# A change to a kernel

A Trainium2 kernel in Tile. Each change is traced through the code before it is run; then its result is given, and at the end why.

## The inputs

From the reference program:

~~~python
kernel_name = 'mk_seq_postln_d2_jaxref_r4_9bc4da'
~~~

The reference program's inputs, by name, type and shape:

~~~text
L0_attn_data: float32 [4, 1024, 1024]
L0_attn_weight: float32 [1024, 1024]
L0_attn_mask: int32 [1024, 1024]
L0_ffn_weight: float32 [1024, 1024]
L0_ffn_bias: float32 [1024]
L0_ffn_lora_A: float32 [3, 16, 1024]
L0_ffn_lora_B: float32 [3, 1024, 16]
L0_ffn_lora_start_indices: int32 [4]
L1_attn_Win: float32 [128, 1024]
L1_attn_bin: float32 [128]
L1_attn_ln1_w: float32 [4, 128]
L1_attn_ln1_b: float32 [4, 128]
L1_attn_phz_re: float32 [4, 128]
L1_attn_phz_im: float32 [4, 128]
L1_attn_lc_re: float32 [4, 128]
L1_attn_lc_im: float32 [4, 128]
L1_attn_sc_lin: float32 [4, 128]
L1_attn_ln2_w: float32 [4, 128]
L1_attn_ln2_b: float32 [4, 128]
L1_attn_W1: float32 [4, 512, 128]
L1_attn_b1: float32 [4, 512]
L1_attn_W2: float32 [4, 128, 512]
L1_attn_b2: float32 [4, 128]
L1_attn_lnl_w: float32 [128]
L1_attn_lnl_b: float32 [128]
L1_attn_Wout: float32 [1024, 128]
L1_attn_bout: float32 [1024]
L1_ffn_W: float32 [1024, 1024]
L1_ffn_b: float32 [1024]
L1_ffn_A: float32 [8, 16, 1024]
L1_ffn_B: float32 [8, 1024, 16]
L1_ffn_router_W: float32 [8, 1024]
L1_ffn_router_b: float32 [8]
~~~

## The kernel

This version passes the check below. Parts that the changes do not touch are left out, as marked.

~~~python
from contextlib import ExitStack
import concourse.bass as bass
import concourse.tile as tile
from concourse import mybir
from concourse._compat import with_exitstack
from concourse.bass import ds
from concourse.masks import make_identity
F32 = mybir.dt.float32
I32 = mybir.dt.int32
AF = mybir.ActivationFunctionType
ALU = mybir.AluOpType
AX = mybir.AxisListType
PSUM = bass.MemoryType.PSUM
P = 128
NB = 4
S = 1024
D = 1024
NT = NB * S // P
TB = S // P
KC = D // P
HF = 512
BLK = 32
N_LORA, R0 = 3, 16
N_EXP, R1 = 8, 16
LORA_SCALE0 = 1.0
LORA_SCALE1 = 2.0
Q_START, Q_STOP = 179, S - 1
DEPTH, DIM, DFF = 4, 128, 512
FC = DFF // P
EPS = 1e-5
U = 512
NU = NB * S // U
_NAMES = ["ln1_w", "ln1_b", "phz_re", "phz_im", "lc_re", "lc_im", "sc_lin", "ln2_w", "ln2_b", "b2"]
COL = {n: i * DEPTH for i, n in enumerate(_NAMES)}
# ... lines 35 to 38 left out
NCOL = COL["bin"] + 3
@with_exitstack
def block_kernel(
# ... lines 42 to 56 left out
    wout_d: bass.AP,
    bout_d: bass.AP,
    w3_d: bass.AP,
    bias3_d: bass.AP,
    a3_d: bass.AP,
    b3_d: bass.AP,
    rw_d: bass.AP,
    rb_d: bass.AP,
    out_d: bass.AP,
):
    nc = tc.nc
    V, A, G, T = nc.vector, nc.scalar, nc.gpsimd, nc.tensor
    NR0 = N_LORA * R0
    NR1 = N_EXP * R1
    const = ctx.enter_context(tc.tile_pool(name="const", bufs=1))
    small = ctx.enter_context(tc.tile_pool(name="small", bufs=2))
    sb = ctx.enter_context(tc.tile_pool(name="sb", bufs=1))
    def dram(name, shape):
        return tc.dram_tile(shape, F32, name=name)
    a0_s = dram("a0_s", [KC, P, KC, P])
    a1_s = dram("a1_s", [KC, P, D])
    a3_s = dram("a3_s", [KC, P, D])
    lo_s = [dram(f"lo{i}_s", [P, D]) for i in range(4)]
    win_s = dram("win_s", [P, KC, DIM])
    wout_s = dram("wout_s", [P, D])
    bias3_s = dram("bias3_s", [1, D])
# ... lines 83 to 88 stand in the diff
    ones = const.tile([P, P], F32, name="ones")
    G.memset(ones, 1.0)
    cen = const.tile([P, P], F32, name="cen")
    V.tensor_scalar(cen, ident, -1.0 / DIM, None, ALU.add)
    avg_d = const.tile([P, 32], F32, name="avg_d")
    G.memset(avg_d, 1.0 / D)
    avg_c = const.tile([P, 32], F32, name="avg_c")
    G.memset(avg_c, 1.0 / DIM)
    eps = const.tile([P, 1], F32, name="eps")
    G.memset(eps, EPS)
    par = const.tile([P, NCOL], F32, name="par")
    nc.sync.dma_start(par, par_d)
    def col(name, i=0):
        return par[:, COL[name] + i : COL[name] + i + 1]
    def cols(name, n=DEPTH):
        return par[:, COL[name] : COL[name] + n]
    rad = const.tile([P, DEPTH], F32, name="rad")
    g1i = const.tile([P, DEPTH], F32, name="g1i")
    g2i = const.tile([P, DEPTH], F32, name="g2i")
    b1c = const.tile([P, DEPTH * FC], F32, name="b1c")
    b2c = const.tile([P, DEPTH], F32, name="b2c")
    binc = const.tile([P, 1], F32, name="binc")
    bias1c = const.tile([P, KC], F32, name="bias1c")
    boutc = const.tile([P, KC], F32, name="boutc")
    csc = const.tile([P, DEPTH, P], F32, name="csc")
    sel = const.tile([NR0, NB], F32, name="sel")
    own = const.tile([P, N_EXP], F32, name="own")
    rw = const.tile([P, KC, N_EXP], F32, name="rw")
    rb = const.tile([P, N_EXP], F32, name="rb")
    def big(name, shape, tag, bufs):
        return sb.tile(shape, F32, name=name, tag=tag, bufs=bufs)
    def half_tile(name):
        return big(name, [P, U], "act", 16)
    def c4(name):
        return big(name, [P, D], "c4", 3)
    def w1_tile(c):
        return big(f"w1_{c}", [P, D], "w1", 8)
    def w3_tile(c):
        return big(f"w3_{c}", [P, D], "w3", 8)
    def z4_tile():
        return big("z4", [P, D], "z4", 2)
    def centre_rows(w, n, out=None):
        out = w if out is None else out
        rs = small.tile([P, 1], F32, name="crow", tag="crow", bufs=4)
        k = w.shape[0]
        A.activation(w, w, AF.Identity, accum_out=rs[:k])
        V.tensor_scalar(rs[:k], rs[:k], 1.0 / n, None, ALU.mult)
        V.tensor_scalar(out, w, rs[:k], None, ALU.subtract)
    def rstd_rows(pool, sums, n, avg, tag):
        seg = n // 4
        ps = pool.tile([P, S // 4], F32, name="var", tag=tag)
        for j in range(4):
            T.matmul(
                ps[ds(32 * j, 32), :seg], lhsT=avg, rhs=sums[:, ds(j * seg, seg)],
                start=True, stop=True, tile_position=(0, 32 * j),
            )
        sd = small.tile([P, S // 4], F32, name="sd", tag=tag, bufs=1)
        A.activation(sd[:, :seg], ps[:, :seg], AF.Sqrt, bias=eps)
        V.reciprocal(sd[:, :seg], sd[:, :seg])
        return sd, seg
    def spread(dst, sd, seg):
        for j in range(4):
            G.partition_broadcast(
# ... lines 152 to 161 stand in the diff
            G.memset(blocks[ds(i * BLK, BLK), ds(i * BLK, BLK)], 1.0)
        def load_xT(g):
            xs = []
            for c in range(KC):
                x = big("xT", [P, U // P, P], "xT", KC)
                nc.sync.dma_start(
                    x, xT_d[ds(g * (U // P), U // P), :, c, :].rearrange("t p n -> p t n")
                )
                xs.append(x.rearrange("p t n -> p (t n)"))
            return xs
        xT = []
        for c in range(KC):
            mk = sb.tile([P, D], I32, name="mk", tag="c4", bufs=3)
            nc.sync.dma_start(mk, mask_d[ds(c * P, P), :])
            w = w3_tile(c)
            nc.sync.dma_start(w, w0_d[ds(c * P, P), :])
            x = big("xT", [P, U // P, P], "xT", KC)
            nc.sync.dma_start(x, xT_d[ds(0, U // P), :, c, :].rearrange("t p n -> p t n"))
# ... lines 180 to 186 stand in the diff
            w3d = w.rearrange("p (n j) -> p n j", j=BLK)
            V.tensor_tensor(w3d, w3d, keep.to_broadcast([P, D // BLK, BLK]), ALU.mult)
            V.tensor_tensor(w[:, ds(c * P, P)], w[:, ds(c * P, P)], ident, ALU.add)
            centre_rows(w, D)
            nc.sync.dma_start(
                a0_s[:, :, c, :].rearrange("o p n -> p o n"),
                w.rearrange("p (o n) -> p o n", n=P),
            )
            w0.append(w)
        first = [psm.tile([P, U], F32, name="first", tag="first") for _ in range(6)]
        for c in range(KC):
            for o in range(6):
                T.matmul(
# ... lines 200 to 206 stand in the diff
            A.copy(z, ps)
            if o == 0:
                A.activation(ssum, ps, AF.Square)
            else:
                sq = big("sq", [P, U], "sq", 2)
                A.activation(sq, ps, AF.Square)
# ... lines 213 to 427 stand in the diff
            tc.add_manual_dep(
                ins.ins, last_pe[0].ins.name,
                mybir.DependencyInfo(
                    mybir.DependencyClass.NoSync, mybir.DependencyReason.DATA
                ),
                reason="dense order",
            )
        last_pe[0] = ins
    def product(lhs, rhs, n):
        ps = mmp.tile([P, U], F32, name="mm", tag="mm")
        for c in range(n):
            ins = T.matmul(ps, lhsT=lhs(c), rhs=rhs(c), start=(c == 0), stop=(c == n - 1))
            if c == 0:
                in_turn(ins)
        return ps
    def norm_rows(ssum):
        rs = big("rs", [P, U], "rs", 3)
        sd, seg = rstd_rows(stp, ssum, U, avg_d, "sd")
        spread(rs, sd, seg)
        return rs
    def stage0(g):
        if g == 0:
            ssum, z = ssum0, z1
            xs, todo = xT, (6, 7)
        else:
            xs, todo = load_xT(g), range(KC)
            ssum, z = big("ssum", [P, U], "ssum", 2), []
        for o in todo:
            if g < 2:
                w = lambda c: w0[c][:, ds(o * P, P)]
            else:
                wo = big("a0", [P, KC, P], "a0", 2)
                nc.sync.dma_start(wo, a0_s[o])
# ... lines 461 to 467 stand in the diff
        V.tensor_scalar(b[:n, :], b[:n, :], gate, None, ALU.mult)
        for c in range(KC):
            for j in range(2):
                ps = product(
                    lambda _: aT[:n, ds(c * P, P)], lambda _: b[:n, ds(j * HF, HF)], 1
                )
                V.tensor_tensor(
                    ws[c][:, ds(j * HF, HF)], ws[c][:, ds(j * HF, HF)], ps, ALU.add
                )
    def load_w(tile_of, src):
        ws = []
        for c in range(KC):
            w = tile_of(c)
            nc.sync.dma_start(w, src[c])
            ws.append(w)
        return ws
    def finish_ln(z, ssum, bias):
        rs = norm_rows(ssum)
        for c in range(KC):
            V.scalar_tensor_tensor(z[c], z[c], bias[:, c : c + 1], rs, ALU.add, ALU.mult)
    def square_in(c, z, bias, ssum):
        b = bias[:, c : c + 1]
        if c == 0:
            A.activation(ssum, z, AF.Square, bias=b)
        else:
            sq = big("sq", [P, U], "sq", 2)
            A.activation(sq, z, AF.Square, bias=b)
            V.tensor_tensor(ssum, ssum, sq, ALU.add)
    def stage1(g, z, rs, w1, h):
        ssum, z2 = big("ssum", [P, U], "ssum", 2), []
        for o in range(KC):
            ps = product(lambda c: w1[c][:, ds(o * P, P)], lambda c: z[c], KC)
            y = half_tile("z2")
            V.tensor_tensor(y, ps, rs, ALU.mult)
            square_in(o, y, bias1c, ssum)
            z2.append(y)
        finish_ln(z2, ssum, bias1c)
        win = c4("win")
        nc.sync.dma_start(win, win_s.rearrange("p c n -> p (c n)"))
        for c in range(KC):
            nc.sync.dma_start(x2_s[g][c], z2[c])
        ps = product(lambda c: win[:, ds(c * DIM, DIM)], lambda c: z2[c], KC)
        A.activation(h[:, ds((g % 2) * U, U)], ps, AF.Identity, bias=binc)
    def leave(g, h):
        wo = c4("wout")
        nc.sync.dma_start(wo, wout_s)
        ssum, z = big("ssum", [P, U], "ssum", 2), []
        for o in range(KC):
            xr = big("x2r", [P, U], "x2r", 2)
            nc.sync.dma_start(xr, x2_s[g][o])
            ps = product(
                lambda _: wo[:, ds(o * P, P)], lambda _: h[:, ds((g % 2) * U, U)], 1
            )
            y = half_tile("x3")
            V.tensor_tensor(y, ps, xr, ALU.add)
# ... lines 523 to 538 stand in the diff
        lg = stp.tile([P, N_EXP], F32, name="lg", tag="sd")
        for c in range(KC):
            qr = small.tile([P, P], F32, name="qr", tag="qr")
            V.tensor_scalar(qr, ones, q[:, c : c + 1], None, ALU.mult)
            T.matmul(lg, lhsT=qr, rhs=rw[:, c, :], start=(c == 0), stop=(c == KC - 1))
        e = small.tile([P, N_EXP], F32, name="e", tag="e")
        V.tensor_tensor(e, lg, rb, ALU.add)
        mx = small.tile([P, 1], F32, name="mx", tag="mx")
        V.tensor_reduce(mx, e, AX.X, ALU.max)
        V.tensor_scalar(e, e, mx, None, ALU.subtract)
        A.activation(e, e, AF.Exp)
        tot = small.tile([P, 1], F32, name="tot", tag="tot")
        V.tensor_reduce(tot, e, AX.X, ALU.add)
        V.reciprocal(tot, tot)
        V.tensor_tensor(e, e, own, ALU.mult)
        mine = small.tile([P, 1], F32, name="mine", tag="mine")
        V.tensor_reduce(mine, e, AX.X, ALU.add)
# ... lines 556 to 562 stand in the diff
            z = z4_tile()
            st = small.tile([P, 2], F32, name="st4", tag="st4", bufs=4)
            for j in range(2):
                js = ds(j * HF, HF)
                ps = product(
                    lambda c: xs[c][:, ds(t * P, P)], lambda c: w3[c][:, js], KC
                )
                V.tensor_tensor(z[:, js], ps, bias[:, js], ALU.add)
                sq = big("sq", [P, U], "sq", 2)
                A.activation(sq, z[:, js], AF.Square, accum_out=st[:, j : j + 1])
            r = small.tile([P, 1], F32, name="r4", tag="r4", bufs=4)
            V.tensor_scalar(st[:, 1:2], st[:, 1:2], 1.0 / D, EPS, ALU.mult, ALU.add)
            A.activation(r, st[:, 0:1], AF.Sqrt, bias=st[:, 1:2], scale=1.0 / D)
            V.reciprocal(r, r)
            V.tensor_scalar(z, z, r, None, ALU.mult)
            nc.sync.dma_start(out_d[ds(g * U + t * P, P), :], z)
    def channel_rs(h):
        sq = big("csq", [P, S], "t", 3)
        A.activation(sq, h, AF.Square)
        sd, seg = rstd_rows(stp, sq, S, avg_c, "sc")
        rs = big("crs", [P, S], "t", 3)
        spread(rs, sd, seg)
        return rs
    def sequence(h):
        for l in range(DEPTH):
            ct, sn = big("ct", [P, S], "ct", 1), big("sn", [P, S], "sn", 1)
            nc.sync.dma_start(ct, ct_s[l])
            nc.sync.dma_start(sn, sn_s[l])
            mw = big("mw", [P, 2 * DFF], "mw", 1)
            nc.sync.dma_start(mw, mw_s[l])
            y = channel_rs(h)
            V.tensor_tensor(y, h, y, ALU.mult)
            A.activation(y, y, AF.Silu, bias=col("ln1_b", l), scale=col("ln1_w", l))
            u = big("u", [P, S], "t", 3)
            decay = rad[:, l : l + 1].to_broadcast([P, S])
            V.tensor_tensor(u, ct, y, ALU.mult)
            V.tensor_tensor_scan(u, decay, u, g1i[:, l : l + 1], ALU.mult, ALU.add)
            V.tensor_tensor(y, sn, y, ALU.mult)
            V.tensor_tensor_scan(y, decay, y, g2i[:, l : l + 1], ALU.mult, ALU.add)
            V.tensor_tensor(u, ct, u, ALU.mult)
            V.tensor_tensor(y, sn, y, ALU.mult)
            V.tensor_tensor(u, u, y, ALU.add)
            for j in range(2):
                js = ds(j * HF, HF)
                cv = ap2.tile([P, HF], F32, name="cv", tag="a")
                T.matmul(cv, lhsT=csc[:, l, :], rhs=u[:, js], start=True, stop=True)
                V.tensor_tensor(h[:, js], h[:, js], cv, ALU.add)
            y = channel_rs(h)
            V.tensor_tensor(y, h, y, ALU.mult)
            for j in range(2):
                js = ds(j * HF, HF)
                o2 = accp.tile([P, HF], F32, name="o2", tag="o2")
                for f in range(FC):
                    a = ap2.tile([P, HF], F32, name="a_ps", tag="a")
                    T.matmul(a, lhsT=mw[:, ds(f * P, P)], rhs=y[:, js], start=True, stop=True)
                    s = big("a_sb", [P, HF], "a_sb", 3)
                    A.activation(s, a, AF.Silu, bias=b1c[:, l * FC + f : l * FC + f + 1])
                    T.matmul(
                        o2, lhsT=mw[:, ds(DFF + f * DIM, DIM)], rhs=s,
                        start=(f == 0), stop=(f == FC - 1),
                    )
                V.scalar_tensor_tensor(
                    h[:, js], o2, b2c[:, l : l + 1], h[:, js], ALU.add, ALU.add
# ... lines 626 to 653 stand in the diff
    def chunked(w):
        return w.reshape(w.shape[0], KC, P).transpose(2, 1, 0)
    x = g["L0_attn_data"].reshape(NB * S, D)
    p = {k[len("L1_attn_"):]: v for k, v in g.items() if k.startswith("L1_attn_")}
    par = [p[n].T for n in _NAMES]
    par.append(p["b1"].reshape(DEPTH * FC, P).T)
    par += [p[n].reshape(DIM, 1) for n in ("bin", "lnl_w", "lnl_b")]
    arrays = {
        "x": x,
        "xT": x.reshape(NT, P, KC, P).transpose(0, 3, 2, 1),
        "w0": g["L0_attn_weight"].T,
        "mask": g["L0_attn_mask"].T,
        "w1": g["L0_ffn_weight"].T,
        "bias1": g["L0_ffn_bias"].reshape(1, D),
        "a1": chunked(g["L0_ffn_lora_A"].reshape(N_LORA * R0, D)),
        "b1": g["L0_ffn_lora_B"].transpose(0, 2, 1).reshape(N_LORA * R0, D),
        "starts": g["L0_ffn_lora_start_indices"].reshape(1, 4),
        "win": chunked(p["Win"]),
        "par": np.concatenate(par, axis=1),
        "mw1": p["W1"].transpose(0, 2, 1),
        "mw2": p["W2"].reshape(DEPTH, DIM, FC, P).transpose(0, 3, 2, 1),
        "wout": p["Wout"].T,
        "bout": p["bout"].reshape(1, D),
        "w3": g["L1_ffn_W"].T,
        "bias3": g["L1_ffn_b"].reshape(1, D),
        "a3": chunked(g["L1_ffn_A"].reshape(N_EXP * R1, D)),
# ... lines 680 to 684 left out
def kernel(**inputs):
# ... lines 686 to 689 left out
    args = [
        nc.dram_tensor(n, a.shape, mybir.dt.from_np(a.dtype), kind="ExternalInput").ap()
        for n, a in arrays.items()
    ]
    args.append(nc.dram_tensor("out_0_dram", (NB * S, D), F32, kind="ExternalOutput").ap())
# ... lines 695 to 698 left out
~~~

## The check

Each version is built for the chip and then run in the instruction-level simulator with its race detector on. The run must end, and the outputs must be finite and agree with the reference within bounds. A version can fail by a data race, a semaphore race, a deadlock, NaN or inf, wrong values, a read of memory that it has not written, or a refusal by the build. The simulator fills memory that was never written with NaN and refuses most reads of bytes that still belong to an earlier tile. Tile gives a tile its slot at its first write; tiles of one tag take their slots in the order in which the code first writes them, while other ready work may be reordered; a deadlock over slots is found when the kernel is built.

## Change 1, to the kernel above

~~~diff
--- before.py
+++ after.py
@@ -83,6 +83,7 @@
     mw_s = [dram(f"mw{l}_s", [P, 2 * DFF]) for l in range(DEPTH)]
     ct_s = [dram(f"ct{l}_s", [P, S]) for l in range(DEPTH)]
     sn_s = [dram(f"sn{l}_s", [P, S]) for l in range(DEPTH)]
+    x3_s = [[dram(f"x3_{g}_{c}_s", [P, U]) for c in range(KC)] for g in range(NU)]
     x2_s = [[dram(f"x2_{g}_{c}_s", [P, U]) for c in range(KC)] for g in range(NU)]
     ident = const.tile([P, P], F32, name="ident")
     make_identity(nc, ident)
@@ -152,10 +153,8 @@
                 dst[:, ds(j * seg, seg)], sd[32 * j : 32 * j + 1, :seg], channels=P
             )
     w0 = []
-    with (
-        tc.tile_pool(name="ps_0", bufs=2, space=PSUM) as ps0,
-        tc.tile_pool(name="ps_m", bufs=6, space=PSUM) as psm,
-    ):
+    stp = ctx.enter_context(tc.tile_pool(name="ps_st", bufs=1, space=PSUM))
+    with tc.tile_pool(name="ps_m", bufs=6, space=PSUM) as psm:
         blocks = const.tile([P, P], F32, name="blocks")
         G.memset(blocks, 0.0)
         for i in range(P // BLK):
@@ -180,7 +179,7 @@
             xT.append(x.rearrange("p t n -> p (t n)"))
             rows = small.tile([P, D // BLK], F32, name="rows", tag="rows")
             V.tensor_reduce(rows, mk.rearrange("p (n j) -> p n j", j=BLK), AX.X, ALU.add)
-            sums = ps0.tile([P, D // BLK], F32, name="sums", tag="ps0")
+            sums = stp.tile([P, D // BLK], F32, name="sums", tag=("sd", "sc")[c % 2])
             T.matmul(sums, lhsT=blocks, rhs=rows, start=True, stop=True)
             keep = small.tile([P, D // BLK, 1], F32, name="keep", tag="keep")
             V.tensor_scalar(keep.rearrange("p n j -> p (n j)"), sums, 0.0, None, ALU.is_gt)
@@ -200,7 +199,6 @@
                     first[o], lhsT=w0[c][:, ds(o * P, P)], rhs=xT[c],
                     start=(c == 0), stop=(c == KC - 1),
                 )
-        prepare = lambda: None
         ssum0 = big("ssum", [P, U], "ssum", 2)
         def evict0(o, ps, ssum):
             z = half_tile("z1")
@@ -213,215 +211,34 @@
                 V.tensor_tensor(ssum, ssum, sq, ALU.add)
             return z
         z1 = [evict0(o, first[o], ssum0) for o in range(6)]
-        def prep_weight(dst, tile_of, src):
-            ws = []
-            for c in range(KC):
-                w = tile_of(c)
-                nc.sync.dma_start(w, src[ds(c * P, P), :])
-                V.tensor_tensor(w[:, ds(c * P, P)], w[:, ds(c * P, P)], ident, ALU.add)
-                centre_rows(w, D)
-                nc.sync.dma_start(dst[c], w)
-                ws.append(w)
-            return ws
-        w1 = prep_weight(a1_s, w1_tile, w1_d)
-        def prep_lora(a_d, b_d, ka, kb, n):
-            at = c4("at_raw")
-            a = at[:, : KC * n].rearrange("p (c n) -> p c n", n=n)
-            nc.sync.dma_start(a, a_d)
-            aT = c4("aT")
-            for g in range(2):
-                tp = ps0.tile([P, HF], F32, name="aTp", tag="ps0")
-                for c in range(4):
-                    T.transpose(tp[:n, ds(c * P, P)], a[:, 4 * g + c, :], ident)
-                A.copy(aT[:n, ds(g * HF, HF)], tp[:n, :])
-            nc.sync.dma_start(lo_s[ka][:n, :], aT[:n, :])
-            b = c4("b_raw")
-            nc.sync.dma_start(b[:n, :], b_d)
-            centre_rows(b[:n, :], D)
-            nc.sync.dma_start(lo_s[kb][:n, :], b[:n, :])
-        prep_lora(a1_d, b1_d, 0, 1, NR0)
-        starts = small.tile([NR0, 4], I32, name="starts", bufs=1)
-        nc.sync.dma_start(starts, start_d.partition_broadcast(NR0))
-        startf = small.tile([NR0, 4], F32, name="startf", bufs=1)
-        V.tensor_copy(startf, starts)
-        need = small.tile([NR0, 1], F32, name="need", bufs=1)
-        G.memset(need, 2.0)
-        for n in range(1, N_LORA):
-            G.affine_select(
-                out=need, in_=need, compare_op=ALU.is_ge, fill=2.0 + n,
-                base=n * R0 - 1, pattern=[[0, 1]], channel_multiplier=-1,
-            )
-        for b in range(NB):
-            le = small.tile([NR0, 4], F32, name="le")
-            V.tensor_scalar(le, startf, float(b), None, ALU.is_le)
-            cnt = small.tile([NR0, 1], F32, name="cnt")
-            V.tensor_reduce(cnt, le, AX.X, ALU.add)
-            V.tensor_scalar(
-                sel[:, b : b + 1], cnt, need, LORA_SCALE0, ALU.is_equal, ALU.mult
-            )
-        braw = small.tile([2 * KC, P], F32, name="braw", bufs=1)
-        nc.sync.dma_start(braw[:KC, :], bias1_d.rearrange("o (c p) -> (o c) p", p=P))
-        nc.sync.dma_start(braw[KC:, :], bout_d.rearrange("o (c p) -> (o c) p", p=P))
-        btp = ps0.tile([P, 2 * KC], F32, name="btp", tag="ps0")
-        T.transpose(btp, braw, ident[: 2 * KC, : 2 * KC])
-        bcol = small.tile([P, 2 * KC], F32, name="bcol", bufs=1)
-        V.tensor_copy(bcol, btp)
-        def centre_cols(dst, src):
-            tot = ps0.tile([P, KC], F32, name="tot", tag="ps0")
-            T.matmul(tot, lhsT=ones, rhs=src, start=True, stop=True)
-            m = small.tile([P, 1], F32, name="mcol")
-            V.tensor_reduce(m, tot, AX.X, ALU.add)
-            V.tensor_scalar(m, m, 1.0 / D, None, ALU.mult)
-            V.tensor_scalar(dst, src, m, None, ALU.subtract)
-        centre_cols(bias1c, bcol[:, :KC])
-        win = c4("win_raw")
-        win3 = win.rearrange("p (c n) -> p c n", n=DIM)
-        nc.sync.dma_start(win3, win_d)
-        wr = small.tile([P, KC, 1], F32, name="wr", bufs=1)
-        V.tensor_reduce(wr.rearrange("p c o -> p (c o)"), win3, AX.X, ALU.add)
-        V.tensor_scalar(wr, wr, 1.0 / DIM, None, ALU.mult)
-        V.tensor_tensor(win3, win3, wr.to_broadcast([P, KC, DIM]), ALU.subtract)
-        nc.sync.dma_start(win_s, win3)
-        for dst, src, n in ((binc, cols("bin", 1), 1), (b2c, cols("b2"), DEPTH)):
-            cp = ps0.tile([P, DEPTH], F32, name="cp", tag="ps0")
-            T.matmul(cp[:, :n], lhsT=cen, rhs=src, start=True, stop=True)
-            V.tensor_copy(dst, cp[:, :n])
-        for l in range(DEPTH):
-            V.tensor_scalar(csc[:, l, :], cen, col("sc_lin", l), None, ALU.mult)
-            mw = c4("mw_raw")
-            nc.sync.dma_start(mw[:, :DFF], mw1_d[l])
-            bp = ps0.tile([P, FC], F32, name="bp", tag="ps0")
-            for f in range(FC):
-                T.matmul(
-                    bp[:, f : f + 1], lhsT=mw[:, ds(f * P, P)], rhs=col("ln2_b", l),
-                    start=True, stop=True,
-                )
-            V.tensor_tensor(
-                b1c[:, ds(l * FC, FC)], par[:, ds(COL["b1"] + l * FC, FC)], bp, ALU.add
-            )
-            V.tensor_scalar(mw[:, :DFF], mw[:, :DFF], col("ln2_w", l), None, ALU.mult)
-            m2 = mw[:, DFF:].rearrange("p (f n) -> p f n", n=DIM)
-            nc.sync.dma_start(m2, mw2_d[l])
-            mr = small.tile([P, FC, 1], F32, name="mr")
-            V.tensor_reduce(mr.rearrange("p f o -> p (f o)"), m2, AX.X, ALU.add)
-            V.tensor_scalar(mr, mr, 1.0 / DIM, None, ALU.mult)
-            V.tensor_tensor(m2, m2, mr.to_broadcast([P, FC, DIM]), ALU.subtract)
-            nc.sync.dma_start(mw_s[l], mw)
-        wo = c4("wout_raw")
-        nc.sync.dma_start(wo, wout_d)
-        op = ps0.tile([P, KC], F32, name="op", tag="ps0")
-        for c in range(KC):
-            T.matmul(
-                op[:, c : c + 1], lhsT=wo[:, ds(c * P, P)], rhs=col("lnl_b"),
-                start=True, stop=True,
-            )
-        V.tensor_tensor(bcol[:, KC:], bcol[:, KC:], op, ALU.add)
-        centre_cols(boutc, bcol[:, KC:])
-        V.tensor_scalar(wo, wo, col("lnl_w"), None, ALU.mult)
-        centre_rows(wo, D)
-        nc.sync.dma_start(wout_s, wo)
-        NLV = 10
-        pc = small.tile([P, NLV, DEPTH], F32, name="pc", bufs=1)
-        ps = small.tile([P, NLV, DEPTH], F32, name="ps", bufs=1)
-        def new(tag, bufs=None):
-            return small.tile([P, DEPTH], F32, name=tag, tag=tag, bufs=bufs)
-        re, im = cols("phz_re"), cols("phz_im")
-        m, t0, t1 = new("m", 1), new("t0"), new("t1")
-        V.tensor_scalar(t0, re, -1.0, None, ALU.mult)
-        V.tensor_tensor(m, re, t0, ALU.max)
-        V.tensor_tensor(m, m, im, ALU.max)
-        V.tensor_scalar(t1, im, -1.0, None, ALU.mult)
-        V.tensor_tensor(m, m, t1, ALU.max)
-        ms, a, b = new("ms", 1), new("a", 1), new("b", 1)
-        V.tensor_scalar(ms, m, 1e-30, None, ALU.max)
-        V.reciprocal(ms, ms)
-        V.tensor_tensor(a, re, ms, ALU.mult)
-        V.tensor_tensor(b, im, ms, ALU.mult)
-        def sumsq(dst, u, v):
-            w = new("sq4")
-            V.tensor_tensor(dst, u, u, ALU.mult)
-            V.tensor_tensor(w, v, v, ALU.mult)
-            V.tensor_tensor(dst, dst, w, ALU.add)
-        q, z, nrm, inv = new("q4", 1), new("z", 1), new("nrm", 1), new("inv", 1)
-        sumsq(q, a, b)
-        V.tensor_scalar(z, q, 1e-20, None, ALU.is_lt)
-        V.tensor_tensor(a, a, z, ALU.add)
-        V.tensor_tensor(q, q, z, ALU.add)
-        A.activation(nrm, q, AF.Sqrt)
-        V.reciprocal(inv, nrm)
-        V.tensor_tensor(inv, inv, q, ALU.mult)
-        V.tensor_tensor(nrm, nrm, inv, ALU.add)
-        V.tensor_scalar(nrm, nrm, 0.5, None, ALU.mult)
-        V.reciprocal(inv, nrm)
-        V.tensor_tensor(pc[:, 0, :], a, inv, ALU.mult)
-        V.tensor_tensor(ps[:, 0, :], b, inv, ALU.mult)
-        V.tensor_tensor(nrm, nrm, m, ALU.mult)
-        A.activation(rad, nrm, AF.Tanh)
-        def unit(c, s):
-            f = new("f")
-            sumsq(f, c, s)
-            V.tensor_scalar(f, f, -0.5, 1.5, ALU.mult, ALU.add)
-            V.tensor_tensor(c, c, f, ALU.mult)
-            V.tensor_tensor(s, s, f, ALU.mult)
-        unit(pc[:, 0, :], ps[:, 0, :])
-        for k in range(1, NLV):
-            c0, s0, c1, s1 = pc[:, k - 1, :], ps[:, k - 1, :], pc[:, k, :], ps[:, k, :]
-            w, v = new("w"), new("v")
-            V.tensor_tensor(w, s0, s0, ALU.mult)
-            V.tensor_tensor(v, c0, c0, ALU.mult)
-            V.tensor_tensor(c1, v, w, ALU.subtract)
-            V.scalar_tensor_tensor(s1, c0, 2.0, s0, ALU.mult, ALU.mult)
-            unit(c1, s1)
-        w, v = new("w"), new("v")
-        V.tensor_tensor(w, pc[:, 0, :], cols("lc_re"), ALU.mult)
-        V.tensor_tensor(v, ps[:, 0, :], cols("lc_im"), ALU.mult)
-        V.tensor_tensor(g1i, w, v, ALU.subtract)
-        w, v = new("w"), new("v")
-        V.tensor_tensor(w, pc[:, 0, :], cols("lc_im"), ALU.mult)
-        V.tensor_tensor(v, ps[:, 0, :], cols("lc_re"), ALU.mult)
-        V.tensor_tensor(w, w, v, ALU.add)
-        V.tensor_scalar(g2i, w, -1.0, None, ALU.mult)
-        for l in range(DEPTH):
-            ct, sn = big("ct", [P, S], "ct", 1), big("sn", [P, S], "sn", 1)
-            V.memset(ct[:, 0:1], 1.0)
-            V.memset(sn[:, 0:1], 0.0)
-            for k in range(NLV):
-                n = 1 << k
-                ck, sk = pc[:, k, l : l + 1], ps[:, k, l : l + 1]
-                lo, hi = ds(0, n), ds(n, n)
-                w1t = big("w1t", [P, S], "t", 3)
-                V.tensor_scalar(w1t[:, :n], sn[:, lo], sk, None, ALU.mult)
-                V.scalar_tensor_tensor(
-                    ct[:, hi], ct[:, lo], ck, w1t[:, :n], ALU.mult, ALU.subtract
-                )
-                w2t = big("w2t", [P, S], "t", 3)
-                V.tensor_scalar(w2t[:, :n], ct[:, lo], sk, None, ALU.mult)
-                V.scalar_tensor_tensor(
-                    sn[:, hi], sn[:, lo], ck, w2t[:, :n], ALU.mult, ALU.add
-                )
-            nc.sync.dma_start(ct_s[l], ct)
-            nc.sync.dma_start(sn_s[l], sn)
-        G.memset(own, 1.0)
-        G.affine_select(
-            out=own, in_=own, compare_op=ALU.is_ge, fill=0.0,
-            base=0, pattern=[[-R1, N_EXP]], channel_multiplier=1,
-        )
-        G.affine_select(
-            out=own, in_=own, compare_op=ALU.is_ge, fill=0.0,
-            base=R1 - 1, pattern=[[R1, N_EXP]], channel_multiplier=-1,
-        )
-        nc.sync.dma_start(rw, rw_d)
-        nc.sync.dma_start(rb, rb_d.partition_broadcast(P))
-        prep_lora(a3_d, b3_d, 2, 3, NR1)
-        b3r = c4("b3r")[:1, :]
-        nc.sync.dma_start(b3r, bias3_d)
-        centre_rows(b3r, D)
-        nc.sync.dma_start(bias3_s, b3r)
-        prep_weight(a3_s, lambda c: z4_tile(), w3_d)
     mmp = ctx.enter_context(tc.tile_pool(name="ps_mm", bufs=3, space=PSUM))
-    stp = ctx.enter_context(tc.tile_pool(name="ps_st", bufs=1, space=PSUM))
     accp = ctx.enter_context(tc.tile_pool(name="ps_acc", bufs=1, space=PSUM))
     ap2 = ctx.enter_context(tc.tile_pool(name="ps_a", bufs=2, space=PSUM))
+    def prep_weight(dst, tile_of, src):
+        ws = []
+        for c in range(KC):
+            w = tile_of(c)
+            nc.sync.dma_start(w, src[ds(c * P, P), :])
+            V.tensor_tensor(w[:, ds(c * P, P)], w[:, ds(c * P, P)], ident, ALU.add)
+            centre_rows(w, D)
+            nc.sync.dma_start(dst[c], w)
+            ws.append(w)
+        return ws
+    def prep_lora(a_d, b_d, ka, kb, n):
+        at = c4("at_raw")
+        a = at[:, : KC * n].rearrange("p (c n) -> p c n", n=n)
+        nc.sync.dma_start(a, a_d)
+        aT = c4("aT")
+        for g in range(2):
+            tp = stp.tile([P, HF], F32, name="aTp", tag="sd")
+            for c in range(4):
+                T.transpose(tp[:n, ds(c * P, P)], a[:, 4 * g + c, :], ident)
+            A.copy(aT[:n, ds(g * HF, HF)], tp[:n, :])
+        nc.sync.dma_start(lo_s[ka][:n, :], aT[:n, :])
+        b = c4("b_raw")
+        nc.sync.dma_start(b[:n, :], b_d)
+        centre_rows(b[:n, :], D)
+        nc.sync.dma_start(lo_s[kb][:n, :], b[:n, :])
     last_pe = [None]
     def in_turn(ins):
         if last_pe[0] is not None:
@@ -461,7 +278,7 @@
                 w = lambda c: wo[:, c, :]
             z.append(evict0(o, product(w, lambda c: xs[c], KC), ssum))
         return z, norm_rows(ssum)
-    def merge(ws, base, ka, kb, n, gate):
+    def merge(ws, ka, kb, n, gate):
         aT, b = c4("aT"), c4("b")
         nc.sync.dma_start(aT[:n, :], lo_s[ka][:n, :])
         nc.sync.dma_start(b[:n, :], lo_s[kb][:n, :])
@@ -523,16 +340,17 @@
             square_in(o, y, boutc, ssum)
             z.append(y)
         finish_ln(z, ssum, boutc)
-        return z
-    def route(xs):
-        qs = small.tile([P, 2, KC], F32, name="qs", tag="qs")
-        for k, (lo, hi) in enumerate(((Q_START, U), (0, Q_STOP - U))):
-            for c in range(KC):
-                junk = big("sq", [P, U], "sq", 2)
-                A.activation(
-                    junk[:, lo:hi], xs[k][c][:, lo:hi], AF.Identity,
-                    accum_out=qs[:, k, c : c + 1],
-                )
+        if g % 2 == 0:
+            qs[g // 2] = small.tile([P, 2, KC], F32, name="qs", tag="qs")
+        lo, hi = ((Q_START, U), (0, Q_STOP - U))[g % 2]
+        for c in range(KC):
+            nc.sync.dma_start(x3_s[g][c], z[c])
+            junk = big("sq", [P, U], "sq", 2)
+            A.activation(
+                junk[:, lo:hi], z[c][:, lo:hi], AF.Identity,
+                accum_out=qs[g // 2][:, g % 2, c : c + 1],
+            )
+    def route(qs):
         q = small.tile([P, KC], F32, name="q", tag="q")
         V.tensor_tensor(q, qs[:, 0, :], qs[:, 1, :], ALU.add)
         V.tensor_scalar(q, q, 1.0 / (Q_STOP - Q_START), None, ALU.mult)
@@ -556,7 +374,12 @@
         g = small.tile([P, 1], F32, name="gate", tag="gate")
         V.tensor_scalar(g, mine, tot, LORA_SCALE1, ALU.mult, ALU.mult)
         return g
-    def stage3(g, xs, w3):
+    def stage3(g, w3):
+        xs = []
+        for c in range(KC):
+            x = half_tile("x3")
+            nc.sync.dma_start(x, x3_s[g][c])
+            xs.append(x)
         bias = c4("bias3")
         nc.sync.dma_start(bias, bias3_s.partition_broadcast(P))
         for t in range(U // P):
@@ -626,28 +449,237 @@
                 )
         y = channel_rs(h)
         V.tensor_tensor(h, h, y, ALU.mult)
-    hs = {}
-    def enter_pair(b, w1):
+    hs, gates, w3s = {}, {}, {}
+    qs = {}
+    def enter(g, w1):
+        z, rs = stage0(g)
+        stage1(g, z, rs, w1, hs[g // 2])
+    def first_of(b, w1):
         hs[b] = big(f"h{b}", [P, S], "h", 2)
-        merge(w1, None, 0, 1, NR0, sel[:, b : b + 1])
-        for g in (2 * b, 2 * b + 1):
-            z, rs = stage0(g)
-            stage1(g, z, rs, w1, hs[b])
-    def leave_pair(b):
-        xs = [leave(2 * b + k, hs[b]) for k in range(2)]
-        gate = route(xs)
-        w3 = load_w(w3_tile, a3_s)
-        merge(w3, None, 2, 3, NR1, gate)
-        for k in range(2):
-            stage3(2 * b + k, xs[k], w3)
-    enter_pair(0, w1)
+        merge(w1, 0, 1, NR0, sel[:, b : b + 1])
+    def gated(b, tile_of):
+        w3 = load_w(tile_of, a3_s)
+        merge(w3, 2, 3, NR1, route(qs[b]))
+        return w3
+    w1 = prep_weight(a1_s, w1_tile, w1_d)
+    prep_lora(a1_d, b1_d, 0, 1, NR0)
+    starts = small.tile([NR0, 4], I32, name="starts", bufs=1)
+    nc.sync.dma_start(starts, start_d.partition_broadcast(NR0))
+    startf = small.tile([NR0, 4], F32, name="startf", bufs=1)
+    V.tensor_copy(startf, starts)
+    need = small.tile([NR0, 1], F32, name="need", bufs=1)
+    G.memset(need, 2.0)
+    for n in range(1, N_LORA):
+        G.affine_select(
+            out=need, in_=need, compare_op=ALU.is_ge, fill=2.0 + n,
+            base=n * R0 - 1, pattern=[[0, 1]], channel_multiplier=-1,
+        )
     for b in range(NB):
-        sequence(hs[b])
-        if b > 0:
-            leave_pair(b - 1)
-        if b + 1 < NB:
-            enter_pair(b + 1, load_w(w1_tile, a1_s))
-    leave_pair(NB - 1)
+        le = small.tile([NR0, 4], F32, name="le")
+        V.tensor_scalar(le, startf, float(b), None, ALU.is_le)
+        cnt = small.tile([NR0, 1], F32, name="cnt")
+        V.tensor_reduce(cnt, le, AX.X, ALU.add)
+        V.tensor_scalar(
+            sel[:, b : b + 1], cnt, need, LORA_SCALE0, ALU.is_equal, ALU.mult
+        )
+    braw = small.tile([2 * KC, P], F32, name="braw", bufs=1)
+    nc.sync.dma_start(braw[:KC, :], bias1_d.rearrange("o (c p) -> (o c) p", p=P))
+    nc.sync.dma_start(braw[KC:, :], bout_d.rearrange("o (c p) -> (o c) p", p=P))
+    btp = stp.tile([P, 2 * KC], F32, name="btp", tag="sd")
+    T.transpose(btp, braw, ident[: 2 * KC, : 2 * KC])
+    bcol = small.tile([P, 2 * KC], F32, name="bcol", bufs=1)
+    V.tensor_copy(bcol, btp)
+    def centre_cols(dst, src):
+        tot = stp.tile([P, KC], F32, name="tot", tag="sd")
+        T.matmul(tot, lhsT=ones, rhs=src, start=True, stop=True)
+        m = small.tile([P, 1], F32, name="mcol")
+        V.tensor_reduce(m, tot, AX.X, ALU.add)
+        V.tensor_scalar(m, m, 1.0 / D, None, ALU.mult)
+        V.tensor_scalar(dst, src, m, None, ALU.subtract)
+    centre_cols(bias1c, bcol[:, :KC])
+    first_of(0, w1)
+    enter(0, w1)
+    win = c4("win_raw")
+    win3 = win.rearrange("p (c n) -> p c n", n=DIM)
+    nc.sync.dma_start(win3, win_d)
+    wr = small.tile([P, KC, 1], F32, name="wr", bufs=1)
+    V.tensor_reduce(wr.rearrange("p c o -> p (c o)"), win3, AX.X, ALU.add)
+    V.tensor_scalar(wr, wr, 1.0 / DIM, None, ALU.mult)
+    V.tensor_tensor(win3, win3, wr.to_broadcast([P, KC, DIM]), ALU.subtract)
+    nc.sync.dma_start(win_s, win3)
+    for dst, src, n in ((binc, cols("bin", 1), 1), (b2c, cols("b2"), DEPTH)):
+        cp = stp.tile([P, DEPTH], F32, name="cp", tag="sd")
+        T.matmul(cp[:, :n], lhsT=cen, rhs=src, start=True, stop=True)
+        V.tensor_copy(dst, cp[:, :n])
+    for l in range(DEPTH):
+        V.tensor_scalar(csc[:, l, :], cen, col("sc_lin", l), None, ALU.mult)
+        mw = c4("mw_raw")
+        nc.sync.dma_start(mw[:, :DFF], mw1_d[l])
+        bp = stp.tile([P, FC], F32, name="bp", tag="sd")
+        for f in range(FC):
+            T.matmul(
+                bp[:, f : f + 1], lhsT=mw[:, ds(f * P, P)], rhs=col("ln2_b", l),
+                start=True, stop=True,
+            )
+        V.tensor_tensor(
+            b1c[:, ds(l * FC, FC)], par[:, ds(COL["b1"] + l * FC, FC)], bp, ALU.add
+        )
+        V.tensor_scalar(mw[:, :DFF], mw[:, :DFF], col("ln2_w", l), None, ALU.mult)
+        m2 = mw[:, DFF:].rearrange("p (f n) -> p f n", n=DIM)
+        nc.sync.dma_start(m2, mw2_d[l])
+        mr = small.tile([P, FC, 1], F32, name="mr")
+        V.tensor_reduce(mr.rearrange("p f o -> p (f o)"), m2, AX.X, ALU.add)
+        V.tensor_scalar(mr, mr, 1.0 / DIM, None, ALU.mult)
+        V.tensor_tensor(m2, m2, mr.to_broadcast([P, FC, DIM]), ALU.subtract)
+        nc.sync.dma_start(mw_s[l], mw)
+    wo = c4("wout_raw")
+    nc.sync.dma_start(wo, wout_d)
+    op = stp.tile([P, KC], F32, name="op", tag="sd")
+    for c in range(KC):
+        T.matmul(
+            op[:, c : c + 1], lhsT=wo[:, ds(c * P, P)], rhs=col("lnl_b"),
+            start=True, stop=True,
+        )
+    V.tensor_tensor(bcol[:, KC:], bcol[:, KC:], op, ALU.add)
+    centre_cols(boutc, bcol[:, KC:])
+    V.tensor_scalar(wo, wo, col("lnl_w"), None, ALU.mult)
+    centre_rows(wo, D)
+    nc.sync.dma_start(wout_s, wo)
+    NLV = 10
+    pc = small.tile([P, NLV, DEPTH], F32, name="pc", bufs=1)
+    ps = small.tile([P, NLV, DEPTH], F32, name="ps", bufs=1)
+    def new(tag, bufs=None):
+        return small.tile([P, DEPTH], F32, name=tag, tag=tag, bufs=bufs)
+    re, im = cols("phz_re"), cols("phz_im")
+    m, t0, t1 = new("m", 1), new("t0"), new("t1")
+    V.tensor_scalar(t0, re, -1.0, None, ALU.mult)
+    V.tensor_tensor(m, re, t0, ALU.max)
+    V.tensor_tensor(m, m, im, ALU.max)
+    V.tensor_scalar(t1, im, -1.0, None, ALU.mult)
+    V.tensor_tensor(m, m, t1, ALU.max)
+    ms, a, b = new("ms", 1), new("a", 1), new("b", 1)
+    V.tensor_scalar(ms, m, 1e-30, None, ALU.max)
+    V.reciprocal(ms, ms)
+    V.tensor_tensor(a, re, ms, ALU.mult)
+    V.tensor_tensor(b, im, ms, ALU.mult)
+    def sumsq(dst, u, v):
+        w = new("sq4")
+        V.tensor_tensor(dst, u, u, ALU.mult)
+        V.tensor_tensor(w, v, v, ALU.mult)
+        V.tensor_tensor(dst, dst, w, ALU.add)
+    q, z, nrm, inv = new("q4", 1), new("z", 1), new("nrm", 1), new("inv", 1)
+    sumsq(q, a, b)
+    V.tensor_scalar(z, q, 1e-20, None, ALU.is_lt)
+    V.tensor_tensor(a, a, z, ALU.add)
+    V.tensor_tensor(q, q, z, ALU.add)
+    A.activation(nrm, q, AF.Sqrt)
+    V.reciprocal(inv, nrm)
+    V.tensor_tensor(inv, inv, q, ALU.mult)
+    V.tensor_tensor(nrm, nrm, inv, ALU.add)
+    V.tensor_scalar(nrm, nrm, 0.5, None, ALU.mult)
+    V.reciprocal(inv, nrm)
+    V.tensor_tensor(pc[:, 0, :], a, inv, ALU.mult)
+    V.tensor_tensor(ps[:, 0, :], b, inv, ALU.mult)
+    V.tensor_tensor(nrm, nrm, m, ALU.mult)
+    A.activation(rad, nrm, AF.Tanh)
+    def unit(c, s):
+        f = new("f")
+        sumsq(f, c, s)
+        V.tensor_scalar(f, f, -0.5, 1.5, ALU.mult, ALU.add)
+        V.tensor_tensor(c, c, f, ALU.mult)
+        V.tensor_tensor(s, s, f, ALU.mult)
+    unit(pc[:, 0, :], ps[:, 0, :])
+    for k in range(1, NLV):
+        c0, s0, c1, s1 = pc[:, k - 1, :], ps[:, k - 1, :], pc[:, k, :], ps[:, k, :]
+        w, v = new("w"), new("v")
+        V.tensor_tensor(w, s0, s0, ALU.mult)
+        V.tensor_tensor(v, c0, c0, ALU.mult)
+        V.tensor_tensor(c1, v, w, ALU.subtract)
+        V.scalar_tensor_tensor(s1, c0, 2.0, s0, ALU.mult, ALU.mult)
+        unit(c1, s1)
+    w, v = new("w"), new("v")
+    V.tensor_tensor(w, pc[:, 0, :], cols("lc_re"), ALU.mult)
+    V.tensor_tensor(v, ps[:, 0, :], cols("lc_im"), ALU.mult)
+    V.tensor_tensor(g1i, w, v, ALU.subtract)
+    w, v = new("w"), new("v")
+    V.tensor_tensor(w, pc[:, 0, :], cols("lc_im"), ALU.mult)
+    V.tensor_tensor(v, ps[:, 0, :], cols("lc_re"), ALU.mult)
+    V.tensor_tensor(w, w, v, ALU.add)
+    V.tensor_scalar(g2i, w, -1.0, None, ALU.mult)
+    for l in range(DEPTH):
+        ct, sn = big("ct", [P, S], "ct", 1), big("sn", [P, S], "sn", 1)
+        V.memset(ct[:, 0:1], 1.0)
+        V.memset(sn[:, 0:1], 0.0)
+        for k in range(NLV):
+            n = 1 << k
+            ck, sk = pc[:, k, l : l + 1], ps[:, k, l : l + 1]
+            lo, hi = ds(0, n), ds(n, n)
+            w1t = big("w1t", [P, S], "t", 3)
+            V.tensor_scalar(w1t[:, :n], sn[:, lo], sk, None, ALU.mult)
+            V.scalar_tensor_tensor(
+                ct[:, hi], ct[:, lo], ck, w1t[:, :n], ALU.mult, ALU.subtract
+            )
+            w2t = big("w2t", [P, S], "t", 3)
+            V.tensor_scalar(w2t[:, :n], ct[:, lo], sk, None, ALU.mult)
+            V.scalar_tensor_tensor(
+                sn[:, hi], sn[:, lo], ck, w2t[:, :n], ALU.mult, ALU.add
+            )
+        nc.sync.dma_start(ct_s[l], ct)
+        nc.sync.dma_start(sn_s[l], sn)
+    G.memset(own, 1.0)
+    G.affine_select(
+        out=own, in_=own, compare_op=ALU.is_ge, fill=0.0,
+        base=0, pattern=[[-R1, N_EXP]], channel_multiplier=1,
+    )
+    G.affine_select(
+        out=own, in_=own, compare_op=ALU.is_ge, fill=0.0,
+        base=R1 - 1, pattern=[[R1, N_EXP]], channel_multiplier=-1,
+    )
+    nc.sync.dma_start(rw, rw_d)
+    nc.sync.dma_start(rb, rb_d.partition_broadcast(P))
+    enter(1, w1)
+    sequence(hs[0])
+    prep_lora(a3_d, b3_d, 2, 3, NR1)
+    b3r = c4("b3r")[:1, :]
+    nc.sync.dma_start(b3r, bias3_d)
+    centre_rows(b3r, D)
+    nc.sync.dma_start(bias3_s, b3r)
+    prep_weight(a3_s, lambda c: z4_tile(), w3_d)
+    w1 = load_w(w1_tile, a1_s)
+    first_of(1, w1)
+    enter(2, w1)
+    enter(3, w1)
+    sequence(hs[1])
+    w1 = load_w(w1_tile, a1_s)
+    leave(0, hs[0])
+    leave(1, hs[0])
+    first_of(2, w1)
+    enter(4, w1)
+    enter(5, w1)
+    sequence(hs[2])
+    leave(2, hs[1])
+    w1 = load_w(w1_tile, a1_s)
+    w3 = gated(0, w3_tile)
+    stage3(0, w3)
+    leave(3, hs[1])
+    stage3(1, w3)
+    first_of(3, w1)
+    enter(6, w1)
+    w3 = gated(1, w3_tile)
+    enter(7, w1)
+    sequence(hs[3])
+    stage3(2, w3)
+    leave(4, hs[2])
+    stage3(3, w3)
+    leave(5, hs[2])
+    w3 = gated(2, w3_tile)
+    stage3(4, w3)
+    leave(6, hs[3])
+    leave(7, hs[3])
+    w3b = gated(3, w1_tile)
+    stage3(5, w3)
+    stage3(6, w3b)
+    stage3(7, w3b)
 def _layout(inputs):
     import numpy as np
     g = {k: np.asarray(v) for k, v in inputs.items()}
~~~

### Trace

1. Hunks in order.
- DRAM tiles `x3_s[g][c]`, [P, U], are added.
- `ps0` goes; `stp` (`ps_st`, bufs=1) opens before `psm`.
- `sums` takes tags "sd"/"sc" alternately.
- `prepare` goes.
- The whole preparation block leaves the `with`; `prep_weight` and `prep_lora` become later functions, with "aTp" on tag "sd".
- `merge` loses `base`.
- `leave` writes `x3_s` and accumulates `qs[g // 2]`; `route` takes `qs`.
- `stage3` reloads eight `x3` tiles.
- The driver is rewritten: preparation is interleaved with `enter` and `sequence`.

2. PSUM banks. Each slot is padded to one bank. In the first phase `stp` has two tags, "sd" and "sc", with bufs=1, so 2 banks, and `psm` has 6: 8 in all. After the `with`, `mmp` takes 3, `accp` 1, `ap2` 2 and `stp` 2: 8 again. The Trainium skill's PSUM page gives 8 banks of 2 KiB per partition, so the total fits exactly. The widest tile under "sd" is `aTp` with 512 fp32, which is 2048 bytes, one bank. This closes.

3. `sums` rotation. For c=0 the tag is "sd", for c=1 "sc", for c=7 "sc". Each tile is read by `V.tensor_scalar(keep..., sums, ...)` in the same trip, and c=2 reuses "sd" after that read. No slot is held across trips.

4. SBUF growth. `qs` keeps its tag "qs" and shape [P, 2, KC]; `x3` stays on "act" with 16 slots. The spilled data goes to DRAM. No pool grows.

5. `x3_s`. Writer: `nc.sync.dma_start(x3_s[g][c], z[c])` in `leave`. Reader: `nc.sync.dma_start(x, x3_s[g][c])` in `stage3`. By the driver, `leave(0)` comes before `stage3(0)`, `leave(3)` before `stage3(3)`, `leave(7)` before `stage3(7)`. The z tiles were finished by `finish_ln(z, ssum, boutc)` just above. The dependency on the DRAM tile runs writer to reader, and this closes.

6. `qs`. For g=0 it allocates `qs[0]` and fills index 0 over (179, 512); g=1 fills index 1 over (0, 511). That matches the old `route` loop. Does the third tile evict a live one, with two slots? `qs[2]` is first written in `leave(4)`, after `gated(0)` has read `qs[0]`. `qs[3]` comes in `leave(6)`, after `gated(1)` read `qs[1]`. Closed.

7. Slots of "h", bufs=2. `hs[2]` is first written in `enter(4)`; `leave(0)` and `leave(1)`, the last readers of `hs[0]`, precede it. `hs[3]` is first written in `enter(6)`, after `leave(3)`. No cycle here.

8. Slots of "w1" and "w3", 8 each. w0 lives on "w3" and is last read in `stage0(1)`, inside `enter(1)`; `gated(0, w3_tile)` comes much later. `gated(1, w3_tile)` follows `stage3(1)`, and `gated(2, w3_tile)` follows `stage3(3)`. `w1` for batch 3 is loaded before `gated(0)`, last read in `enter(7)`, and `gated(3, w1_tile)` comes after that. Closed.

9. "act" with 16. `enter` holds 8 z1 and 8 z2; the z1 tiles are free once each product has read them all. z1 for o=0..5 is taken before `enter(0)`, which adds 6 and 7. `stage3` adds 8 that end with its products. No wait runs backwards.

10. The moved preparation: who writes each operand before its first read? For `first_of(0, w1)`: `lo_s[0]` and `lo_s[1]` come from `prep_lora(a1_d, b1_d, 0, 1, NR0)`, `sel` from the loop over `b`; both stand above. For `stage0(0)`: w0, xT, z1, ssum0 exist. For the products of `stage1(0)`: w1 is prepared and `bias1c` is written by `centre_cols(bias1c, bcol[:, :KC])`, just above. These are in order.

11. The rest of `stage1`, which the diff does not touch, reads two more things:
`nc.sync.dma_start(win, win_s.rearrange("p c n -> p (c n)"))` and
`A.activation(h[:, ds((g % 2) * U, U)], ps, AF.Identity, bias=binc)`.
Are `win_s` and `binc` written before `enter(0, w1)`? The writer of `win_s` is `nc.sync.dma_start(win_s, win3)`, and it stands after `enter(0, w1)`, following `win = c4("win_raw")`. The writer of `binc` is `V.tensor_copy(dst, cp[:, :n])` in the loop over `(binc, ...)`, also after it. In the earlier version both stood in the preparation block, wholly before `enter_pair(0, w1)`.

12. Could reordering save it? Tile derives dependencies from the order of the traced accesses. The read of `win_s` is traced first, so the later store is a write after a read and must wait for that read. The same holds for `binc`. No schedule puts the writes first. No printed line before `enter(0, w1)` writes either buffer: `binc` is only declared with `const.tile([P, 1], F32, name="binc")`, and `win_s` only with `dram("win_s", [P, KC, DIM])`.

13. Consequence by hand at g=0: the load brings [P, 1024] from DRAM bytes never written into `win`, the product with z2 uses it, and the bias read takes a [P, 1] tile that has no contents and, by first write, no slot. At g=1, `enter(1, w1)` comes after the preparation and is correct. Only the first half of `hs[0]` is spoiled.

14. The other moved values: `rad`, `g1i`, `g2i`, `b1c`, `b2c`, `csc`, `mw_s`, `ct_s`, `sn_s` precede `sequence(hs[0])`. `wout_s` and `boutc` precede `leave(0)`. `own`, `rw`, `rb`, `a3_s`, `lo_s[2]`, `lo_s[3]`, `bias3_s` precede `gated(0)` and `stage3(0)`. All in order.

15. Weighing: the slot and bank questions close, while step 11 is certain on every schedule. The first unit should consume `win_s` and `binc` before anything writes them, so the forecast is a read of unwritten memory. NaN spreading from that read would be a later sign of the same fault, and a build objection to an unwritten tile is only a lesser possibility.

Verdict before the run: it reads memory that it has not written, or goes out of bounds (chance of passing: 3 in 100).

### Result

The version produced NaN or inf.

~~~text
NonfiniteError: win_s_73 has 131072 nan elements, 100%
~~~

## Trying a fix

Step 11 found this fault: `win_s_73` is the DRAM tile `win_s`, whose 128 x 8 x 128 = 131072 elements `enter(0, w1)` loads before their store. `binc` has the same slip. A repair must write both before that call, so the first unit moves below both writers.

~~~diff
--- before.py
+++ after.py
@@ -498,6 +498,4 @@
         V.tensor_scalar(dst, src, m, None, ALU.subtract)
     centre_cols(bias1c, bcol[:, :KC])
-    first_of(0, w1)
-    enter(0, w1)
     win = c4("win_raw")
     win3 = win.rearrange("p (c n) -> p c n", n=DIM)
@@ -512,4 +510,6 @@
         T.matmul(cp[:, :n], lhsT=cen, rhs=src, start=True, stop=True)
         V.tensor_copy(dst, cp[:, :n])
+    first_of(0, w1)
+    enter(0, w1)
     for l in range(DEPTH):
         V.tensor_scalar(csc[:, l, :], cen, col("sc_lin", l), None, ALU.mult)
~~~

The store to `win_s` and the copy into `binc` now precede the first unit's reads, so both become tracked read-after-write dependencies. The remaining preparation stays interleaved. No tile is added; `win_raw` releases its "c4" slot after its store, and each `cp` releases "sd" after its copy. The risk left is a second fault hidden by the NaN, in the reordered driver or in lines left out; the printed slot orders show none. Chance of passing: 88 in 100.

The patched version passed the check.

The pass bears out that placing the first unit below the writers of `win_s` and `binc` removes the fault. The message names only `win_s`; the early read of `binc` is read off the code and was not tested apart. The patched version was not run on a chip. The patch cures the fault: the two calls keep their form, and the reads of `win_s` and `binc` in `enter(0, w1)` gain real writers. It gives up having that part of the preparation come after the first unit in code order. Lifting the `win` block and the `binc` loop above `first_of(0, w1)` would give the same order.

## Why change 1 failed

Tile keeps conflicting accesses to one buffer in code order, so a load traced before the only store cannot receive its data. The order is read off the code; the check's stated NaN fill accounts for the 131072 NaN elements in the message. Before change 1, the preparation block stood wholly above `enter_pair(0, w1)`. A chip would be harmed too: by the code order the first unit's projection would use whatever bytes lay in that DRAM buffer (not run).

The trace in hindsight. Right about the cause: step 11 decided it, and step 12 showed that reordering cannot help. The kind of failure was misjudged in step 15, "NaN spreading from that read would be a later sign": the message is the non-finite error itself. Step 13's "Only the first half of `hs[0]` is spoiled" holds only up to `sequence(hs[0])`: its `V.tensor_tensor_scan` calls run along all S columns, so NaN in the first half would be carried into the second.

To carry over. When preparation is interleaved with a pipeline's calls, list every DRAM scratch buffer and constant tile that each moved call reads, including in unchanged function bodies, and find its writer above that call.
